# A change to a kernel

A Trainium2 kernel in raw Bass. Each change is traced through the code before it is run; then its result is given, and at the end why.

## The inputs

From the reference program:

~~~python
kernel_name = 'mk_flamingo_gated_d1_seqx_r4_268c7f'
~~~

The reference program's inputs, by name, type and shape:

~~~text
x: float32 [32, 128, 512]
ctx_2048: float32 [32, 128, 512]
g_xattn: float32 [1]
g_ffn: float32 [1]
L0_xattn_q_w: float32 [512, 512]
L0_xattn_q_b: float32 [512]
L0_xattn_k_w: float32 [512, 512]
L0_xattn_k_b: float32 [512]
L0_xattn_v_w: float32 [512, 512]
L0_xattn_v_b: float32 [512]
L0_xattn_k_img_w: float32 [512, 512]
L0_xattn_k_img_b: float32 [512]
L0_xattn_v_img_w: float32 [512, 512]
L0_xattn_v_img_b: float32 [512]
L0_xattn_o_w: float32 [512, 512]
L0_xattn_o_b: float32 [512]
L0_xattn_norm_q_w: float32 [512]
L0_xattn_norm_k_w: float32 [512]
L0_xattn_norm_k_img_w: float32 [512]
L0_ffn_gate_w: float32 [512, 8]
L0_ffn_up_w: float32 [512, 2048]
L0_ffn_down_w: float32 [2048, 512]
L0_ffn_expert_weight: float32 [512, 512]
L0_ffn_ln_gamma: float32 [512]
L0_ffn_ln_beta: float32 [512]
~~~

## The kernel

This version passes the check below. Parts that the changes do not touch are left out, as marked.

~~~python
from contextlib import ExitStack
import concourse.bass as bass
from concourse import mybir
F32 = mybir.dt.float32
F32R = mybir.dt.float32r
ALU = mybir.AluOpType
ACT = mybir.ActivationFunctionType
AX = mybir.AxisListType
P = 128
D = 512
KT = D // P
NH = 16
HD = D // NH
HG = P // HD
NG = NH // HG
EPS_LN = 1e-5
EPS_RMS = 1e-6
DMA = 16
def flamingo_layer(nc, t, out):
# ... lines 20 to 22 left out
    NE = t["gate"].shape[1] // KT
    GB = D // P
    NGRP = NB // GB
    x2_dram = nc.dram_tensor("x2_scratch", [NB, P, D], F32, kind="Internal").ap()
    def at_least(eng, sem, value, apart=False):
        if isinstance(value, int) and value <= 0:
            return
        eng.wait_ge(sem, value)
        if apart and not isinstance(value, int):
            eng.sem_inc(passed[eng], 1)
    with ExitStack() as whole:
        def sem(name):
# ... lines 35 to 45 stand in the diff
        s_tanh = sem("tanh_done")
        s_pow = sem("powers_set")
        def mm3(eng, dst, stat, mov, first=True, last=True):
            n = len(stat)
            for k, ((ah, al), (bh, bl)) in enumerate(zip(stat, mov)):
                eng.matmul(dst, ah, bh, start=first and k == 0, stop=False)
                eng.matmul(dst, ah, bl, start=False, stop=False)
                mm = eng.matmul(dst, al, bh, start=False, stop=last and k == n - 1)
            return mm
        with ExitStack() as ctx:
            W = {n: (sb(ctx, n + "_hi", [P, KT, D], F32R), sb(ctx, n + "_lo", [P, KT, D], F32R))
                 for n in ("wk", "wq", "wv", "wo")}
            bk = sb(ctx, "bk", [P, D])
            bq = sb(ctx, "bq", [P, D])
            bv = sb(ctx, "bv", [P, D])
            tgbo = sb(ctx, "tgbo", [P, D])
            nqk = sb(ctx, "nqk", [P, D])
            xin = [sb(ctx, f"xin{n}", [P, D]) for n in range(2)]
            cin = [sb(ctx, f"cin{n}", [P, D]) for n in range(2)]
            xres = [sb(ctx, f"xres{n}", [P, D]) for n in range(2)]
            x2 = [sb(ctx, f"x2_{n}", [P, D]) for n in range(2)]
            xn = sb(ctx, "xn", [P, D])
# ... lines 68 to 79 stand in the diff
            st6, mv = sb(ctx, "st6", [P, 6]), sb(ctx, "mv", [P, 2])
            var, rstd = sb(ctx, "var", [P, 1]), sb(ctx, "rstd", [P, 1])
# ... lines 82 to 103 stand in the diff
                for b in range(3):
                    slot(b, b % 2)
                with eng.Fori(0, (NB - 6) // 2) as i:
                    for j in range(2):
                        slot(i * 2 + (3 + j), (3 + j) % 2)
                for b in range(NB - 3, NB + 1):
                    slot(b, b % 2)
                if after:
                    after()
            def parity_count(b, par):
# ... lines 114 to 119 stand in the diff
                def load(b, par, src, dst, s):
                    sp.dma_start(dst[par][:, :], src[b]).then_inc(s[par], DMA)
                def before():
                    sp.dma_start(ident[:, :], t["ident"]).then_inc(s_const, DMA)
                    for n in range(2):
                        sp.dma_start(gains[:, n:n + 1], t[("g_xattn", "g_ffn")[n]].broadcast_to([P, 1])).then_inc(s_const, DMA)
# ... lines 126 to 153 stand in the diff
                def after():
                    for n in range(2):
                        sp.wait_ge(st_x2[n], NB // 2 * DMA)
                run(sp, slot, before, after)
            @block.tensor
            def _(pe):
                wk, wq, wv, wo = ([(h[:, k, :], l[:, k, :]) for k in range(KT)] for h, l in (W[n] for n in ("wk", "wq", "wv", "wo")))
                cT = [(cols(cT_hi, k), cols(cT_lo, k)) for k in range(KT)]
                xT = [(cols(xnT_hi, k), cols(xnT_lo, k)) for k in range(KT)]
                def turn(src, dst, s):
                    for k in range(KT):
                        mm = pe.transpose(cols(dst, k), cols(src, k), ident[:, :])
# ... lines 166 to 321 stand in the diff
                def copy(dst, src):
# ... lines 323 to 448 stand in the diff
            feed_forward(nc, ctx, t, out, x2_dram, bank, ident, tanh_g, powers, s_const, n_const, at_least, mm3)
def feed_forward(nc, ctx, t, out, x2_dram, bank, ident, tanh_g, powers, s_const, n_const, at_least, mm3):
    NB = t["x"].shape[0]
    NI = t["down"].shape[1] // D
    NE = t["gate"].shape[1] // KT
    GB = D // P
    NGRP = NB // GB
    def sb(name, shape, dt=F32):
        return ctx.enter_context(nc.sbuf_tensor(name, shape, dt))
    def sem(name):
        return ctx.enter_context(nc.semaphore(name))
    up_hi, up_lo = sb("up_hi", [P, NI, KT * P], F32R), sb("up_lo", [P, NI, KT * P], F32R)
# ... lines 461 to 464 left out
    xT_hi, xT_lo = sb("fxT_hi", [P, KT, D], F32R), sb("fxT_lo", [P, KT, D], F32R)
    hT_hi = [sb(f"hT_hi{n}", [P, D], F32R) for n in range(2)]
    hT_lo = [sb(f"hT_lo{n}", [P, D], F32R) for n in range(2)]
    relu, hid = sb("relu", [P, D]), sb("hid", [P, D])
    xin = [sb(f"fxin{n}", [P, D]) for n in range(2)]
    xn = [sb(f"fxn{n}", [P, D]) for n in range(2)]
    moe = [sb(f"moe{n}", [P, D]) for n in range(2)]
# ... lines 472 to 475 left out
    top, route = sb("top", [P, GB, 8]), sb("route", [P, GB])
    st6, mv, var, rstd = sb("fst6", [P, 6]), sb("fmv", [P, 2]), sb("fvar", [P, 1]), sb("frstd", [P, 1])
# ... lines 478 to 480 left out
    stage = y
    ld_s = [sem(f"ld_s{n}") for n in range(nstage)]
    fh, fl, fcst, ld_g = sem("f_hi"), sem("f_lo"), sem("f_consts"), sem("ld_g")
    ld_x, ld_r, st_o = ([sem(f"f{s}{n}") for n in range(2)] for s in ("ld_x", "ld_r", "st_o"))
    pe_T, pe_G, pe_TG, pe_U, pe_D, pe_E = (sem("fpe_" + n) for n in ("T", "G", "TG", "U", "D", "E"))
    ac_T, ac_G, ac_r, ac_h, ac_m = (sem("fac_" + n) for n in ("T", "G", "r", "h", "m"))
    dv_T, dv_bs, dv_st, dv_top, dv_s, dv_h, dv_l, dv_y, dv_yb, dv_ys, dv_a, dv_o = (
        sem("fdv_" + n) for n in ("T", "bs", "st", "top", "s", "h", "l", "y", "yb", "ys", "a", "o"))
    po_var, po_rs, po_xn, po_r, po_yv, po_ys = (sem("fpo_" + n) for n in ("var", "rs", "xn", "r", "yv", "ys"))
    def run(eng, group, before=None, after=None):
# ... lines 491 to 509 left out
    def _(sp):
# ... lines 511 to 540 left out
        def sp_res(g, j):
            at_least(sp, st_o[j % 2], half(g, j), apart=True)
            sp.dma_start(res[j % 2][:, :], x2_dram[g * GB + j]).then_inc(ld_r[j % 2], DMA)
        def after():
            finish(NGRP - 1)
            for n in range(2):
                sp.wait_ge(st_o[n], (NB // 2 + 1) * DMA)
        run(sp, group, before, after)
    @block.tensor
    def _(pe):
        def turn(g, j):
            at_least(pe, po_xn, g * GB + (j + 1))
            if not (static(g) and g == 0 and j == 0):
                if j:
                    at_least(pe, ac_T, g * GB + j)
                    at_least(pe, dv_T, g * GB + j)
                else:
                    at_least(pe, dv_top, g)
            for k in range(KT):
                mm = pe.transpose(bank[7][:, k * P:(k + 1) * P], xn[j % 2][:, k * P:(k + 1) * P], ident[:, :])
            mm.then_inc(pe_T, 1)
        def upward(g, i):
            if static(g) and g == 0:
                pe.wait_ge(fl, 2 * i + 2)
            if i < 2:
# ... lines 566 to 572 stand in the diff
            if static(g) and g == 0:
                pe.wait_ge(fl, 2 * i + 3)
            at_least(pe, dv_l, g * NI + (i + 1))
            for j in range(GB):
# ... lines 577 to 583 stand in the diff
            if static(g) and g == 0 and j == 0:
                pe.wait_ge(fl, len(pieces) + 1)
            c = slice(j * P, (j + 1) * P)
            if j == 0:
# ... lines 588 to 594 stand in the diff
                turn(0, j)
        def group(g):
            last = static(g) and g == NGRP - 1
            at_least(pe, ac_T, g * GB + GB)
            at_least(pe, dv_T, g * GB + GB)
            at_least(pe, ac_m, g * GB)
            if static(g) and g == 0:
                pe.wait_ge(fl, 1)
            mm3(pe, bank[6][0:NE, :], [(ga_hi[:, k * NE:(k + 1) * NE], ga_lo[:, k * NE:(k + 1) * NE]) for k in range(KT)],
                [(xT_hi[:, k, :], xT_lo[:, k, :]) for k in range(KT)]).then_inc(pe_G, 1)
            upward(g, 0)
            at_least(pe, ac_G, g + 1, apart=True)
            for j in range(GB):
                mm = pe.transpose(bank[7][:, j * NE:(j + 1) * NE], lg[0:NE, j * P:(j + 1) * P], ident[0:NE, 0:NE])
            mm.then_inc(pe_TG, 1)
# ... lines 610 to 613 left out
            if not last:
                turn(g + 1, 0)
            downward(g, NI - 1)
            for j in range(1, GB):
                expert(g, j)
                if not last:
                    turn(g + 1, j)
        run(pe, group, before)
    @block.scalar
    def _(act):
        def copy(dst, src):
# ... lines 625 to 631 stand in the diff
            for n, (_, hi, _) in enumerate(pieces):
                act.wait_ge(ld_s[n % nstage], (n // nstage + 1) * DMA)
                copy(hi, stage[n % nstage][:, :]).then_inc(fh, 1)
                if n < GB:
                    hi_T(0, n)
# ... lines 637 to 643 stand in the diff
        def weigh(g, j):
# ... lines 645 to 651 stand in the diff
            copy(lg[:, :], bank[6][0:NE, :]).then_inc(ac_G, 1)
            for i in range(NI):
                tile_hi(g, i)
# ... lines 655 to 660 left out
    def _(dve):
        def stats(g, j):
            at_least(dve, ld_x[j % 2], half(g, j))
            at_least(dve, po_xn, g * GB + j)
            dve.bn_stats(st6[:, :], xin[j % 2][:, :]).then_inc(dv_bs, 1)
            at_least(dve, dv_bs, g * GB + (j + 1), apart=True)
            dve.bn_aggr(mv[:, :], st6[:, :]).then_inc(dv_st, 1)
# ... lines 668 to 674 stand in the diff
            stats(0, 1)
            dve.wait_ge(ld_g, 3 * DMA)
            dve.tensor_scalar(gamma[:, :], gamma[:, :], tanh_g[:, 1:2], None, ALU.mult).then_inc(fcst, 1)
            dve.tensor_scalar(beta[:, :], beta[:, :], tanh_g[:, 1:2], None, ALU.mult).then_inc(fcst, 1)
            dve.wait_ge(fh, 1)
            dve.tensor_tensor(ga_lo[:, :], ga_raw[:, :], ga_hi[:, :].bitcast(F32), ALU.subtract).then_inc(fl, 1)
            for n, (_, hi, lo) in enumerate(pieces):
                dve.wait_ge(fh, n + 2)
                dve.tensor_tensor(lo, stage[n % nstage][:, :], hi.bitcast(F32), ALU.subtract).then_inc(fl, 1)
# ... lines 684 to 689 left out
        def hidden(g, i):
            at_least(dve, ac_h, g * NI + i)
            at_least(dve, dv_l, g * NI + i)
            at_least(dve, ac_r, g * NI + (i + 1))
            dve.tensor_tensor(hid[:, :], relu[:, :], relu[:, :], ALU.mult).then_inc(dv_h, 1)
            at_least(dve, ac_h, g * NI + (i + 1))
            dve.tensor_tensor(hT_lo[i % 2][:, :], hid[:, :], hT_hi[i % 2][:, :].bitcast(F32), ALU.subtract).then_inc(dv_l, 1)
        def routing(g):
            at_least(dve, pe_TG, g + 1)
            at_least(dve, ac_m, g * GB, apart=True)
            for j in range(GB):
                i = dve.max(top[:, j, :], bank[7][:, j * NE:(j + 1) * NE])
            i.then_inc(dv_top, 1)
            at_least(dve, dv_top, g + 1)
            dve.tensor_tensor(route[:, :], top[:, :, 0], top[:, :, 1], ALU.add).then_inc(dv_s, 1)
# ... lines 705 to 711 stand in the diff
            at_least(dve, dv_yb, g * GB + (j + 1), apart=True)
            dve.bn_aggr(ymv[:, j, :], yst6[:, j, :]).then_inc(dv_ys, 1)
        def result(g, j):
            at_least(dve, dv_ys, g * GB + (j + 1))
            dve.scalar_tensor_tensor(out=y[j][:, :], in0=y[j][:, :], scalar=ymv[:, j, 0:1], in1=gamma[:, :],
                                     op0=ALU.subtract, op1=ALU.mult).then_inc(dv_a, 1)
            at_least(dve, dv_a, g * GB + (j + 1))
            at_least(dve, po_ys, g * GB + (j + 1))
            at_least(dve, po_r, g * GB + (j + 1))
            dve.scalar_tensor_tensor(out=res[j % 2][:, :], in0=y[j][:, :], scalar=yrstd[:, j:j + 1], in1=res[j % 2][:, :],
                                     op0=ALU.mult, op1=ALU.add).then_inc(dv_o, 1)
# ... lines 723 to 749 left out
        def normalise(g, j):
            at_least(pool, dv_st, g * GB + (j + 1), apart=True)
            pool.tensor_scalar(var[:, :], mv[:, 1:2], EPS_LN, None, ALU.add).then_inc(po_var, 1)
            at_least(pool, po_var, g * GB + (j + 1))
            pool.tensor_tensor(rstd[:, :], var[:, :], powers[:, 0:1], ALU.pow).then_inc(po_rs, 1)
            at_least(pool, pe_T, g * GB + (j - 1))
            at_least(pool, po_rs, g * GB + (j + 1), apart=True)
            pool.tensor_scalar(xn[j % 2][:, :], xin[j % 2][:, :], mv[:, 0:1], rstd[:, 0:1], ALU.subtract, ALU.mult).then_inc(po_xn, 1)
# ... lines 758 to 792 left out
    nb = ctxt.shape[0]
# ... lines 794 to 824 left out
~~~

## The check

Each version is built for the chip and then run in the instruction-level simulator with its race detector on. The run must end, and the outputs must be finite and agree with the reference within bounds. A version can fail by a data race, a semaphore race, a deadlock, NaN or inf, wrong values, a read of memory that it has not written, or a refusal by the build. The simulator fills memory that was never written with NaN and refuses most reads of bytes that still belong to an earlier tile. The race detector takes semaphore waits and drains, with what follows from them, as order. Queue order serves between TensorE's matmuls and transposes, except in the row-tile case below; on another engine it does not order a compute instruction's write after an earlier compute instruction's read, whatever the distance. It also counts as data races, when nothing orders them, two engines on one PSUM bank and 32-partition quadrant, reads included; two matmuls from different row tiles of one tiling mode into one bank and quadrant; and two Pool instructions in which different Q7 cores both read or both write the same 16 partitions, the cores being counted from each operand's start partition. A wait on an engine's compute instruction covers its earlier compute instructions. Most reads of SBUF or PSUM bytes last written under another tensor's name are refused, padding included.

## Change 1, to the kernel above

~~~diff
--- before.py
+++ after.py
@@ -35,11 +35,13 @@
             return whole.enter_context(nc.semaphore(name))
         def sb(ctx, name, shape, dt=F32):
             return ctx.enter_context(nc.sbuf_tensor(name, shape, dt))
-        bank = [whole.enter_context(nc.psum_tensor(f"bank{n}", [P, D], F32)) for n in range(8)]
+        wide = whole.enter_context(nc.psum_tensor("wide", [P, NG, D], F32))
+        bank = [wide[:, n, :] for n in range(NG)]
+        bank += [whole.enter_context(nc.psum_tensor(f"bank{n}", [P, D], F32))[:, :] for n in range(NG, 8)]
         ident = sb(whole, "ident", [P, P])
         gains = sb(whole, "gains", [P, 2])
         tanh_g = sb(whole, "tanh_g", [P, 2])
-        powers = sb(whole, "powers", [P, 1 + HG])
+        powers = sb(whole, "powers", [P, 1])
         s_const = sem("constants_loaded")
         n_const = DMA * 3
         passed = {e: sem(f"passed_{n}") for n, e in enumerate((nc.sync, nc.tensor, nc.vector, nc.gpsimd))}
@@ -68,12 +70,12 @@
             xnT_hi, xnT_lo = sb(ctx, "xnT_hi", [P, D], F32R), sb(ctx, "xnT_lo", [P, D], F32R)
             cT_hi, cT_lo = sb(ctx, "cT_hi", [P, D], F32R), sb(ctx, "cT_lo", [P, D], F32R)
             kb, qb, vb = sb(ctx, "kb", [P, D]), sb(ctx, "qb", [P, D]), sb(ctx, "vb", [P, D])
-            kf = sb(ctx, "kf", [P, D])
+            kf, qf = sb(ctx, "kf", [P, D]), sb(ctx, "qf", [P, D])
             junk_k, junk_q = sb(ctx, "junk_k", [P, D]), sb(ctx, "junk_q", [P, D])
             v_hi, v_lo = sb(ctx, "v_hi", [P, D], F32R), sb(ctx, "v_lo", [P, D], F32R)
             qT_hi, qT_lo = sb(ctx, "qT_hi", [P, D], F32R), sb(ctx, "qT_lo", [P, D], F32R)
-            kd_hi = sb(ctx, "kd_hi", [P, NG, HG, P], F32R)
-            kd_lo = sb(ctx, "kd_lo", [P, NG, HG, P], F32R)
+            kT = sb(ctx, "kT", [P, 2, NG, P], F32R)
+            kd = sb(ctx, "kd", [P, 2, NG, HG, P], F32R)
             prob = sb(ctx, "prob", [P, NG, HG * P])
             pT_hi, pT_lo = sb(ctx, "pT_hi", [P, NG, HG * P], F32R), sb(ctx, "pT_lo", [P, NG, HG * P], F32R)
             aT_hi, aT_lo = sb(ctx, "aT_hi", [P, NG, P], F32R), sb(ctx, "aT_lo", [P, NG, P], F32R)
@@ -82,22 +84,27 @@
             ssk, ssq = sb(ctx, "ssk", [P, 1]), sb(ctx, "ssq", [P, 1])
             mk, mq = sb(ctx, "mk", [P, 1]), sb(ctx, "mq", [P, 1])
             rk, rq = sb(ctx, "rk", [P, 1]), sb(ctx, "rq", [P, 1])
-            mx, nb = sb(ctx, "mx", [P, NH]), sb(ctx, "nb", [P, NH])
-            rs, rr = sb(ctx, "rs", [P, NH]), sb(ctx, "rr", [P, NH])
-            stage = [prob[:, :, :].rearrange("p g n -> p (g n)"), kb, ]
+            nmx = sb(ctx, "nmx", [P, NH])
+            rs = sb(ctx, "rs", [P, NH])
+            rr = sb(ctx, "rr", [P, NH])
+            w_stage = [prob[:, :, :], sb(ctx, "w_stage", [P, KT, D])[:, :, :]]
             ld_w, ld_b = [sem(f"ld_w{n}") for n in range(4)], sem("ld_b")
             ld_x, ld_c, ld_r, st_x2 = ([sem(f"{s}{n}") for n in range(2)] for s in ("ld_x", "ld_c", "ld_r", "st_x2_"))
-            wh, wl, cst, kdz = sem("weights_hi"), sem("weights_lo"), sem("row_consts"), sem("kd_zero")
+            wh, wl, cst, kdz, kd_in = sem("weights_hi"), sem("weights_lo"), sem("row_consts"), sem("kd_zero"), sem("kd_in")
             pe_K, pe_Q, pe_Tx, pe_TP, pe_PV, pe_V, pe_Tk, pe_Tq, pe_S, pe_O = (
                 sem("pe_" + n) for n in ("K", "Q", "Tx", "TP", "PV", "V", "Tk", "Tq", "S", "O"))
-            dv_kb, dv_qb, dv_kf, dv_xT, dv_pT, dv_aT, dv_vb, dv_kT, dv_qT, dv_mx, dv_nb, dv_x2, dv_bs, dv_st = (
-                sem("dv_" + n) for n in ("kb", "qb", "kf", "xT", "pT", "aT", "vb", "kT", "qT", "mx", "nb", "x2", "bs", "st"))
+            dv_kb, dv_qb, dv_kf, dv_qf, dv_xT, dv_pT, dv_aT, dv_vb, dv_kT, dv_qT, dv_mx, dv_rr, dv_x2, dv_bs, dv_st, dv_xn = (
+                sem("dv_" + n) for n in ("kb", "qb", "kf", "qf", "xT", "pT", "aT", "vb", "kT", "qT", "mx", "rr", "x2", "bs", "st", "xn"))
             ac_sk, ac_sq, ac_xT, ac_pT, ac_aT, ac_v, ac_kT, ac_qT, ac_c, ac_e = (
                 sem("ac_" + n) for n in ("sk", "sq", "xT", "pT", "aT", "v", "kT", "qT", "c", "e"))
-            po_mk, po_rk, po_mq, po_rq, po_v, po_c, po_r, po_var, po_rs, po_xn, po_rr, po_p = (
-                sem("po_" + n) for n in ("mk", "rk", "mq", "rq", "v", "c", "r", "var", "rs", "xn", "rr", "p"))
+            po_mk, po_rk, po_mq, po_rq, po_v, po_c, po_r, po_var, po_rs, po_p = (
+                sem("po_" + n) for n in ("mk", "rk", "mq", "rq", "v", "c", "r", "var", "rs", "p"))
+            BK, BQ, BTX, BTK, BTQ, BV, BO = (bank[n] for n in (4, 5, 6, 5, 7, 5, 6))
+            BTP = [bank[n] for n in (7, 4, 6, 4)]
             def has(b):
                 return not isinstance(b, int) or 0 <= b < NB
+            def first(b):
+                return isinstance(b, int) and b == 0
             def run(eng, slot, before=None, after=None):
                 if before:
                     before()
@@ -114,6 +121,8 @@
                 return (b - par) // 2 * DMA + DMA if isinstance(b, int) else (b - par) * (DMA // 2) + DMA
             def cols(a, k):
                 return a[:, k * P:(k + 1) * P]
+            def strip(h):
+                return slice(h * HD, (h + 1) * HD)
             block = ctx.enter_context(nc.Block())
             @block.sync
             def _(sp):
@@ -126,28 +135,33 @@
                     load(0, 0, t["x"], xin, ld_x)
                     load(0, 0, t["ctxT"], cin, ld_c)
                     for n, name in enumerate(("wk", "wq", "wv", "wo")):
-                        if n:
-                            sp.wait_ge(wl, n)
-                        sp.dma_start(prob[:, :, :], t[name].rearrange("p (k n) -> p k n", k=KT)).then_inc(ld_w[n], DMA)
-                        if n == 0:
+                        if n >= 2:
+                            sp.wait_ge(wl, n - 1)
+                        sp.dma_start(w_stage[n % 2], t[name].rearrange("p (k n) -> p k n", k=KT)).then_inc(ld_w[n], DMA)
+                        if n == 1:
                             for dst, src in ((bk, "bk"), (bq, "bq"), (bv, "bv"), (tgbo, "bo"), (nqk, "nq"), (junk_k, "nk")):
                                 sp.dma_start(dst[:, :], t[src].broadcast_to([P, D])).then_inc(ld_b, DMA)
                             load(1, 1, t["x"], xin, ld_x)
                             load(1, 1, t["ctxT"], cin, ld_c)
-                    sp.wait_ge(po_xn, 1)
+                    sp.wait_ge(dv_xn, 1)
                     load(2, 0, t["x"], xin, ld_x)
                 def slot(b, par):
                     if has(b) and has(b + 3):
-                        at_least(sp, po_xn, b + 2, apart=True)
+                        at_least(sp, dv_xn, b + 2, apart=True)
                         load(b + 3, 1 - par, t["x"], xin, ld_x)
                     if has(b) and has(b + 2):
                         at_least(sp, ac_c, b + 1, apart=True)
                         at_least(sp, po_c, b + 1, apart=True)
                         load(b + 2, par, t["ctxT"], cin, ld_c)
                     if has(b):
-                        at_least(sp, st_x2[par], parity_count(b - 2, par) if has(b - 2) else 0, apart=True)
                         at_least(sp, dv_x2, b - 1, apart=True)
                         load(b, par, t["x"], xres, ld_r)
+                        if first(b):
+                            sp.wait_ge(kdz, 1)
+                        at_least(sp, ac_kT, b + 1, apart=True)
+                        at_least(sp, dv_kT, b + 1, apart=True)
+                        for h in range(HG):
+                            sp.dma_start(kd[strip(h), :, :, h, :].bitcast(F32), kT[strip(h), :, :, :].bitcast(F32)).then_inc(kd_in, DMA)
                     if has(b - 1):
                         at_least(sp, dv_x2, b, apart=True)
                         sp.dma_start(x2_dram[b - 1], x2[1 - par][:, :]).then_inc(st_x2[1 - par], DMA)
@@ -166,156 +180,186 @@
                     mm.then_inc(s, 1)
                 def turn_x(b):
                     at_least(pe, dv_x2, b - 2)
-                    at_least(pe, po_xn, b + 1)
-                    turn(xn, bank[6], pe_Tx)
+                    at_least(pe, dv_xn, b + 1)
+                    turn(xn, BTX, pe_Tx)
+                def turn_probs(a, b, g):
+                    if g == 0:
+                        at_least(pe, dv_qT, a + 1)
+                    if g == 1 and has(b):
+                        at_least(pe, dv_kb, b + 1)
+                    if g == 2 and has(b + 1):
+                        at_least(pe, dv_xT, b + 2)
+                    if g == 3:
+                        at_least(pe, dv_pT, a * NG + 2)
+                    at_least(pe, po_p, a * NG + (g + 1))
+                    for h in range(HG):
+                        mm = pe.transpose(cols(BTP[g], h), prob[:, g, h * P:(h + 1) * P], ident[:, :])
+                    mm.then_inc(pe_TP, 1)
+                def values(a, g):
+                    if g == 0:
+                        at_least(pe, ac_v, a + 1)
+                        at_least(pe, po_v, a + 1)
+                    at_least(pe, dv_pT, a * NG + (g + 1))
+                    mm = mm3(pe, bank[g], [(cols(v_hi, g), cols(v_lo, g))], [(pT_hi[:, g, :], pT_lo[:, g, :])])
+                    if g == NG - 1:
+                        mm.then_inc(pe_PV, 1)
+                def scores(b):
+                    at_least(pe, dv_qT, b + 1)
+                    at_least(pe, kd_in, (b + 1) * (HG * DMA))
+                    for g in range(NG):
+                        mm3(pe, bank[g], [(cols(qT_hi, g), cols(qT_lo, g))],
+                            [tuple(kd[:, n, g, :, :].rearrange("p h k -> p (h k)") for n in range(2))]).then_inc(pe_S, 1)
                 def before():
                     pe.wait_ge(s_const, n_const)
                     turn_x(0)
                 def slot(b, par):
                     a = b - 1
                     if has(b):
-                        if isinstance(b, int) and b == 0:
-                            pe.wait_ge(wh, 1)
+                        if first(b):
                             pe.wait_ge(wl, 1)
-                        at_least(pe, ac_c, b + 1)
                         at_least(pe, po_c, b + 1)
-                        mm3(pe, bank[4][:, :], cT, wk).then_inc(pe_K, 1)
-                        if isinstance(b, int) and b == 0:
-                            pe.wait_ge(wh, 2)
+                        at_least(pe, dv_pT, a * NG + NG)
+                        mm3(pe, BK, cT, wk).then_inc(pe_K, 1)
+                        if first(b):
                             pe.wait_ge(wl, 2)
-                        at_least(pe, ac_xT, b + 1)
+                        at_least(pe, dv_vb, b)
                         at_least(pe, dv_xT, b + 1)
-                        mm3(pe, bank[5][:, :], xT, wq).then_inc(pe_Q, 1)
+                        mm3(pe, BQ, xT, wq).then_inc(pe_Q, 1)
                         if has(b + 1):
                             turn_x(b + 1)
                     if has(a):
-                        def turn_probs(g):
-                            if g == 0:
-                                at_least(pe, dv_vb, a + 1)
-                            if has(b) and g == 1:
-                                at_least(pe, dv_kb, b + 1)
-                            if has(b) and g == 2:
-                                at_least(pe, dv_qb, b + 1)
-                            if g == 3 and has(b) and has(b + 1):
-                                at_least(pe, ac_xT, b + 2)
-                                at_least(pe, dv_xT, b + 2)
-                            at_least(pe, po_p, a * NG + (g + 1))
-                            for h in range(HG):
-                                mm = pe.transpose(cols(bank[(7, 4, 5, 6)[g]], h), prob[:, g, h * P:(h + 1) * P], ident[:, :])
-                            mm.then_inc(pe_TP, 1)
-                        turn_probs(0)
-                        for g in range(NG):
-                            if g + 1 < NG:
-                                turn_probs(g + 1)
-                            if g == 0:
-                                at_least(pe, ac_v, a + 1)
-                                at_least(pe, po_v, a + 1)
-                            at_least(pe, ac_pT, a * NG + (g + 1))
-                            at_least(pe, dv_pT, a * NG + (g + 1))
-                            mm = mm3(pe, bank[g][:, :], [(cols(v_hi, g), cols(v_lo, g))], [(pT_hi[:, g, :], pT_lo[:, g, :])])
-                        mm.then_inc(pe_PV, 1)
-                    if has(b):
-                        if isinstance(b, int) and b == 0:
-                            pe.wait_ge(wh, 3)
+                        turn_probs(a, b, 0)
+                        turn_probs(a, b, 1)
+                        values(a, 0)
+                    if has(b):
+                        at_least(pe, dv_qb, b + 1)
+                        at_least(pe, dv_kf, b + 1)
+                        turn(kf, BTK, pe_Tk)
+                    if has(a):
+                        turn_probs(a, b, 2)
+                        values(a, 1)
+                    if has(b):
+                        at_least(pe, dv_qf, b + 1)
+                        turn(qf, BTQ, pe_Tq)
+                    if has(a):
+                        turn_probs(a, b, 3)
+                        values(a, 2)
+                        values(a, 3)
+                    if has(b):
+                        if first(b):
                             pe.wait_ge(wl, 3)
-                        mm3(pe, bank[7][:, :], cT, wv).then_inc(pe_V, 1)
-                        at_least(pe, dv_kf, b + 1)
-                        turn(kf, bank[4], pe_Tk)
-                        turn(qb, bank[5], pe_Tq)
-                    if has(a):
-                        at_least(pe, ac_aT, a + 1)
-                        at_least(pe, dv_aT, a + 1)
-                    if has(b):
-                        at_least(pe, ac_kT, b + 1)
                         at_least(pe, dv_kT, b + 1)
-                        at_least(pe, ac_qT, b + 1)
-                        at_least(pe, dv_qT, b + 1)
-                        for g in range(NG):
-                            mm3(pe, bank[g][:, :], [(cols(qT_hi, g), cols(qT_lo, g))],
-                                [(kd_hi[:, g, :, :].rearrange("p h k -> p (h k)"), kd_lo[:, g, :, :].rearrange("p h k -> p (h k)"))]).then_inc(pe_S, 1)
-                    if has(a):
-                        if isinstance(b, int) and a == 0:
-                            pe.wait_ge(wh, 4)
+                        mm3(pe, BV, cT, wv).then_inc(pe_V, 1)
+                    if has(a):
+                        at_least(pe, dv_aT, (a + 1) * HG)
+                    if has(b):
+                        scores(b)
+                    if has(a):
+                        if isinstance(a, int) and a == 0:
                             pe.wait_ge(wl, 4)
-                        mm3(pe, bank[6][:, :], [(aT_hi[:, g, :], aT_lo[:, g, :]) for g in range(NG)], wo).then_inc(pe_O, 1)
+                        mm3(pe, BO, [(aT_hi[:, g, :], aT_lo[:, g, :]) for g in range(NG)], wo).then_inc(pe_O, 1)
                 run(pe, slot, before)
             @block.vector
             def _(dve):
+                def sub(dst, a, hi):
+                    return dve.tensor_tensor(dst, a, hi.bitcast(F32), ALU.subtract)
                 def stats(b, par):
                     at_least(dve, ld_x[par], parity_count(b, par))
                     at_least(dve, po_rs, b)
-                    at_least(dve, po_xn, b)
                     dve.bn_stats(st6[:, :], xin[par][:, :]).then_inc(dv_bs, 1)
+                    at_least(dve, dv_xn, b)
                     at_least(dve, dv_bs, b + 1, apart=True)
                     dve.bn_aggr(mv[:, :], st6[:, :]).then_inc(dv_st, 1)
-                def split_xT(b):
+                def normalise(b, par):
+                    at_least(dve, po_rs, b + 1)
+                    at_least(dve, pe_Tx, b)
+                    dve.tensor_scalar(xn[:, :], xin[par][:, :], mv[:, 0:1], rstd[:, 0:1], ALU.subtract, ALU.mult).then_inc(dv_xn, 1)
+                def lo_xT(b):
                     at_least(dve, ac_xT, b + 1)
-                    dve.tensor_tensor(xnT_lo[:, :], bank[6][:, :], xnT_hi[:, :].bitcast(F32), ALU.subtract).then_inc(dv_xT, 1)
+                    sub(xnT_lo[:, :], BTX, xnT_hi[:, :]).then_inc(dv_xT, 1)
+                def lo_probs(a, g):
+                    at_least(dve, ac_pT, a * NG + (g + 1))
+                    sub(pT_lo[:, g, :], BTP[g], pT_hi[:, g, :]).then_inc(dv_pT, 1)
+                def maxima(b, g):
+                    at_least(dve, pe_S, b * NG + (g + 1))
+                    at_least(dve, ac_e, b * NG + (g + 1) - NG)
+                    dve.tensor_reduce(nmx[:, g * HG:(g + 1) * HG], bank[g].rearrange("p (h k) -> p h k", h=HG),
+                                      AX.X, ALU.max, negate=True).then_inc(dv_mx, 1)
+                def inverse(b, g):
+                    at_least(dve, ac_e, b * NG + (g + 1))
+                    at_least(dve, po_p, b * NG + (g + 1) - NG)
+                    hs = slice(g * HG, (g + 1) * HG)
+                    dve.reciprocal(rr[:, hs], rs[:, hs]).then_inc(dv_rr, 1)
                 def before():
-                    dve.memset(kd_hi[:, :, :, :].bitcast(mybir.dt.uint32), 0).then_inc(kdz, 1)
-                    dve.memset(kd_lo[:, :, :, :].bitcast(mybir.dt.uint32), 0).then_inc(kdz, 1)
                     stats(0, 0)
+                    dve.memset(kd[:, :, :, :, :].bitcast(mybir.dt.uint32), 0).then_inc(kdz, 1)
+                    normalise(0, 0)
                     for n, name in enumerate(("wk", "wq", "wv", "wo")):
                         dve.wait_ge(wh, n + 1)
-                        dve.tensor_tensor(W[name][1][:, :, :], prob[:, :, :], W[name][0][:, :, :].bitcast(F32), ALU.subtract).then_inc(wl, 1)
+                        sub(W[name][1][:, :, :], w_stage[n % 2], W[name][0][:, :, :]).then_inc(wl, 1)
                         if n == 0:
+                            lo_xT(0)
+                        if n == 1:
                             dve.wait_ge(ld_b, 6 * DMA)
                             dve.tensor_tensor(nqk[:, :], nqk[:, :], junk_k[:, :], ALU.mult).then_inc(cst, 1)
                             dve.wait_ge(s_tanh, 1)
                             dve.tensor_scalar(tgbo[:, :], tgbo[:, :], tanh_g[:, 0:1], None, ALU.mult).then_inc(cst, 1)
-                            split_xT(0)
                             stats(1, 1)
+                            normalise(1, 1)
                     dve.wait_ge(cst, 2)
                 def slot(b, par):
                     a = b - 1
+                    if has(a):
+                        for g in range(3):
+                            inverse(a, g)
                     if has(b):
                         at_least(dve, pe_K, b + 1)
-                        dve.tensor_tensor(kb[:, :], bank[4][:, :], bk[:, :], ALU.add).then_inc(dv_kb, 1)
+                        dve.tensor_tensor(kb[:, :], BK, bk[:, :], ALU.add).then_inc(dv_kb, 1)
+                    if has(a):
+                        inverse(a, 3)
+                    if has(b):
                         at_least(dve, pe_Q, b + 1)
-                        dve.tensor_tensor(qb[:, :], bank[5][:, :], bq[:, :], ALU.add).then_inc(dv_qb, 1)
+                        dve.tensor_tensor(qb[:, :], BQ, bq[:, :], ALU.add).then_inc(dv_qb, 1)
                         at_least(dve, po_rk, b + 1)
                         dve.scalar_tensor_tensor(out=kf[:, :], in0=kb[:, :], scalar=rk[:, 0:1], in1=nqk[:, :],
                                                  op0=ALU.mult, op1=ALU.mult).then_inc(dv_kf, 1)
                         if has(b + 1):
-                            split_xT(b + 1)
-                    if has(a):
-                        for g in range(NG):
-                            at_least(dve, ac_pT, a * NG + (g + 1))
-                            dve.tensor_tensor(pT_lo[:, g, :], bank[(7, 4, 5, 6)[g]][:, :], pT_hi[:, g, :].bitcast(F32), ALU.subtract).then_inc(dv_pT, 1)
-                        at_least(dve, ac_aT, a + 1)
+                            lo_xT(b + 1)
+                    if has(a):
+                        lo_probs(a, 0)
+                        lo_probs(a, 1)
+                    if has(b):
+                        at_least(dve, po_rq, b + 1)
+                        dve.tensor_scalar(qf[:, :], qb[:, :], rq[:, 0:1], None, ALU.mult).then_inc(dv_qf, 1)
+                        at_least(dve, ac_kT, b + 1)
+                        sub(kT[:, 1, :, :], BTK.rearrange("p (g k) -> p g k", g=NG), kT[:, 0, :, :]).then_inc(dv_kT, 1)
+                    if has(a):
+                        lo_probs(a, 2)
+                    if has(b):
+                        at_least(dve, ac_qT, b + 1)
+                        sub(qT_lo[:, :], BTQ, qT_hi[:, :]).then_inc(dv_qT, 1)
+                    if has(a):
+                        lo_probs(a, 3)
                         for h in range(HG):
-                            q = slice(h * HD, (h + 1) * HD)
-                            for g in range(NG):
-                                i = dve.tensor_tensor(aT_lo[q, g, :], bank[g][q, h * P:(h + 1) * P], aT_hi[q, g, :].bitcast(F32), ALU.subtract)
-                        i.then_inc(dv_aT, 1)
+                            at_least(dve, ac_aT, a * HG + (h + 1))
+                            sub(aT_lo[strip(h), :, :], wide[strip(h), :, h * P:(h + 1) * P], aT_hi[strip(h), :, :]).then_inc(dv_aT, 1)
                     if has(b):
                         at_least(dve, pe_V, b + 1)
                         at_least(dve, po_v, b)
-                        dve.tensor_tensor(vb[:, :], bank[7][:, :], bv[:, :], ALU.add).then_inc(dv_vb, 1)
-                        at_least(dve, ac_kT, b + 1)
-                        for h in range(HG):
-                            q = slice(h * HD, (h + 1) * HD)
-                            i = dve.tensor_tensor(kd_lo[q, :, h, :], bank[4][q, :].rearrange("p (g k) -> p g k", g=NG),
-                                                  kd_hi[q, :, h, :].bitcast(F32), ALU.subtract)
-                        i.then_inc(dv_kT, 1)
-                        at_least(dve, ac_qT, b + 1)
-                        dve.tensor_tensor(qT_lo[:, :], bank[5][:, :], qT_hi[:, :].bitcast(F32), ALU.subtract).then_inc(dv_qT, 1)
-                        at_least(dve, po_rq, b + 1)
+                        dve.tensor_tensor(vb[:, :], BV, bv[:, :], ALU.add).then_inc(dv_vb, 1)
                         for g in range(NG):
-                            hs = slice(g * HG, (g + 1) * HG)
-                            at_least(dve, pe_S, b * NG + (g + 1))
-                            dve.tensor_reduce(mx[:, hs], bank[g][:, :].rearrange("p (h k) -> p h k", h=HG), AX.X, ALU.max).then_inc(dv_mx, 1)
-                            at_least(dve, dv_mx, b * NG + (g + 1))
-                            dve.tensor_scalar(nb[:, hs], mx[:, hs], rq[:, 0:1], -1.0, ALU.mult, ALU.mult).then_inc(dv_nb, 1)
+                            maxima(b, g)
+                    if has(b) and has(b + 2):
+                        stats(b + 2, par)
                     if has(a):
                         at_least(dve, po_r, a + 1)
                         if has(a - 2):
                             at_least(dve, st_x2[1 - par], parity_count(a - 2, 1 - par))
                         at_least(dve, pe_O, a + 1)
-                        dve.scalar_tensor_tensor(out=x2[1 - par][:, :], in0=bank[6][:, :], scalar=tanh_g[:, 0:1],
+                        dve.scalar_tensor_tensor(out=x2[1 - par][:, :], in0=BO, scalar=tanh_g[:, 0:1],
                                                  in1=xres[1 - par][:, :], op0=ALU.mult, op1=ALU.add).then_inc(dv_x2, 1)
                     if has(b) and has(b + 2):
-                        stats(b + 2, par)
+                        normalise(b + 2, par)
                 run(dve, slot, before)
             @block.scalar
             def _(act):
@@ -323,126 +367,118 @@
                     return act.activation(dst, src, ACT.Copy)
                 def hi_xT(b):
                     at_least(act, pe_Tx, b + 1)
-                    copy(xnT_hi[:, :], bank[6][:, :]).then_inc(ac_xT, 1)
+                    copy(xnT_hi[:, :], BTX).then_inc(ac_xT, 1)
                 def hi_ctx(b, par):
                     at_least(act, ld_c[par], parity_count(b, par))
                     at_least(act, pe_V, b)
                     copy(cT_hi[:, :], cin[par][:, :]).then_inc(ac_c, 1)
+                def hi_probs(a, g):
+                    at_least(act, pe_TP, a * NG + (g + 1))
+                    copy(pT_hi[:, g, :], BTP[g]).then_inc(ac_pT, 1)
+                def exps(b, g):
+                    at_least(act, dv_mx, b * NG + (g + 1))
+                    at_least(act, dv_rr, b * NG + (g + 1) - NG)
+                    for h in range(HG):
+                        n = g * HG + h
+                        i = act.activation(prob[:, g, h * P:(h + 1) * P], cols(bank[g], h), ACT.Exp,
+                                           bias=nmx[:, n:n + 1], scale=1.0, accum_out=rs[:, n:n + 1])
+                    i.then_inc(ac_e, 1)
                 def before():
                     act.wait_ge(s_const, n_const)
                     act.activation(tanh_g[:, :], gains[:, :], ACT.Tanh).then_inc(s_tanh, 1)
                     hi_ctx(0, 0)
                     for n, name in enumerate(("wk", "wq", "wv", "wo")):
                         act.wait_ge(ld_w[n], DMA)
-                        copy(W[name][0][:, :, :], prob[:, :, :]).then_inc(wh, 1)
+                        copy(W[name][0][:, :, :], w_stage[n % 2]).then_inc(wh, 1)
                         if n == 0:
                             hi_xT(0)
-                    act.wait_ge(kdz, 2)
                     act.wait_ge(wl, 4)
                     act.wait_ge(cst, 2)
-                def exps(b, g):
-                    at_least(act, dv_nb, b * NG + (g + 1))
-                    at_least(act, po_rr, b * NG + (g + 1) - NG)
-                    for h in range(HG):
-                        n = g * HG + h
-                        i = act.activation(prob[:, g, h * P:(h + 1) * P], cols(bank[g], h), ACT.Exp,
-                                           bias=nb[:, n:n + 1], scale=rq[:, 0:1], accum_out=rs[:, n:n + 1])
-                    i.then_inc(ac_e, 1)
                 def slot(b, par):
                     a = b - 1
-                    if has(a):
-                        exps(a, 0)
-                        exps(a, 1)
                     if has(b):
                         at_least(act, dv_kb, b + 1)
                         at_least(act, po_mk, b)
                         act.activation(junk_k[:, :], kb[:, :], ACT.Square, accum_out=ssk[:, :]).then_inc(ac_sk, 1)
-                    if has(a):
-                        exps(a, 2)
-                        exps(a, 3)
-                    if has(b):
+                        if has(b + 1):
+                            hi_xT(b + 1)
                         at_least(act, dv_qb, b + 1)
                         at_least(act, po_mq, b)
                         act.activation(junk_q[:, :], qb[:, :], ACT.Square, accum_out=ssq[:, :]).then_inc(ac_sq, 1)
-                        if has(b + 1):
-                            hi_xT(b + 1)
-                    if has(a):
-                        for g in range(NG):
-                            at_least(act, pe_TP, a * NG + (g + 1))
-                            copy(pT_hi[:, g, :], bank[(7, 4, 5, 6)[g]][:, :]).then_inc(ac_pT, 1)
+                    if has(a):
+                        hi_probs(a, 0)
+                        hi_probs(a, 1)
+                    if has(b):
+                        at_least(act, pe_Tk, b + 1)
+                        at_least(act, kd_in, b * (HG * DMA))
+                        copy(kT[:, 0, :, :], BTK.rearrange("p (g k) -> p g k", g=NG)).then_inc(ac_kT, 1)
+                    if has(a):
+                        hi_probs(a, 2)
+                    if has(b):
+                        at_least(act, pe_Tq, b + 1)
+                        copy(qT_hi[:, :], BTQ).then_inc(ac_qT, 1)
+                    if has(a):
+                        hi_probs(a, 3)
                         at_least(act, pe_PV, a + 1)
                         for h in range(HG):
-                            q = slice(h * HD, (h + 1) * HD)
-                            for g in range(NG):
-                                i = copy(aT_hi[q, g, :], bank[g][q, h * P:(h + 1) * P])
-                        i.then_inc(ac_aT, 1)
+                            copy(aT_hi[strip(h), :, :], wide[strip(h), :, h * P:(h + 1) * P]).then_inc(ac_aT, 1)
                     if has(b):
                         at_least(act, dv_vb, b + 1)
                         copy(v_hi[:, :], vb[:, :]).then_inc(ac_v, 1)
-                        at_least(act, pe_Tk, b + 1)
-                        for h in range(HG):
-                            q = slice(h * HD, (h + 1) * HD)
-                            i = copy(kd_hi[q, :, h, :], bank[4][q, :].rearrange("p (g k) -> p g k", g=NG))
-                        i.then_inc(ac_kT, 1)
-                        at_least(act, pe_Tq, b + 1)
-                        copy(qT_hi[:, :], bank[5][:, :]).then_inc(ac_qT, 1)
-                        if has(b + 1):
-                            hi_ctx(b + 1, 1 - par)
+                        for g in range(NG):
+                            exps(b, g)
+                            if g == 0 and has(b + 1):
+                                hi_ctx(b + 1, 1 - par)
                 run(act, slot, before)
             @block.gpsimd
             def _(pool):
+                def power(r, m, got, count, s):
+                    at_least(pool, got, count)
+                    pool.tensor_tensor(r[:, :], m[:, :], powers[:, 0:1], ALU.pow).then_inc(s, 1)
                 def inv_rms(b, ss, m, r, got, s_m, s_r, scale):
                     at_least(pool, got, b + 1, apart=True)
                     pool.tensor_scalar(m[:, :], ss[:, :], scale / D, scale * EPS_RMS, ALU.mult, ALU.add).then_inc(s_m, 1)
-                    at_least(pool, s_m, b + 1)
-                    pool.tensor_tensor(r[:, :], m[:, :], powers[:, 0:1], ALU.pow).then_inc(s_r, 1)
+                    power(r, m, s_m, b + 1, s_r)
                 def lo_ctx(b, par):
                     at_least(pool, ac_c, b + 1)
                     pool.tensor_tensor(cT_lo[:, :], cin[par][:, :], cT_hi[:, :].bitcast(F32), ALU.subtract).then_inc(po_c, 1)
-                def normalise(b, par):
+                def inv_std(b):
+                    at_least(pool, dv_xn, b)
                     at_least(pool, dv_st, b + 1, apart=True)
                     pool.tensor_scalar(var[:, :], mv[:, 1:2], EPS_LN, None, ALU.add).then_inc(po_var, 1)
-                    at_least(pool, po_var, b + 1)
-                    pool.tensor_tensor(rstd[:, :], var[:, :], powers[:, 0:1], ALU.pow).then_inc(po_rs, 1)
-                    at_least(pool, po_rs, b + 1)
-                    at_least(pool, pe_Tx, b, apart=True)
-                    pool.tensor_scalar(xn[:, :], xin[par][:, :], mv[:, 0:1], rstd[:, 0:1], ALU.subtract, ALU.mult).then_inc(po_xn, 1)
+                    power(rstd, var, po_var, b + 1, po_rs)
                 def divide(b, g):
-                    hs = slice(g * HG, (g + 1) * HG)
-                    at_least(pool, ac_e, b * NG + (g + 1))
-                    pool.tensor_tensor(rr[:, hs], rs[:, hs], powers[:, 1:], ALU.pow).then_inc(po_rr, 1)
-                    at_least(pool, po_rr, b * NG + (g + 1))
+                    at_least(pool, dv_rr, b * NG + (g + 1))
                     p = prob[:, g, :].rearrange("p (h k) -> p h k", h=HG)
-                    pool.tensor_tensor(p, p, rr[:, hs].unsqueeze(2).broadcast_to([P, HG, P]), ALU.mult).then_inc(po_p, 1)
+                    r = rr[:, g * HG:(g + 1) * HG].unsqueeze(2).broadcast_to([P, HG, P])
+                    pool.tensor_tensor(p, p, r, ALU.mult).then_inc(po_p, 1)
                 def before():
-                    pool.memset(powers[:, 0:1], -0.5).then_inc(s_pow, 1)
-                    pool.memset(powers[:, 1:], -1.0).then_inc(s_pow, 1)
+                    pool.memset(powers[:, :], -0.5).then_inc(s_pow, 1)
+                    pool.wait_ge(s_pow, 1)
+                    inv_std(0)
                     lo_ctx(0, 0)
-                    pool.wait_ge(s_pow, 2)
-                    normalise(0, 0)
-                    normalise(1, 1)
+                    inv_std(1)
                 def slot(b, par):
                     a = b - 1
                     if has(a):
-                        divide(a, 0)
-                        divide(a, 1)
+                        for g in range(3):
+                            divide(a, g)
                     if has(b):
                         inv_rms(b, ssk, mk, rk, ac_sk, po_mk, po_rk, 1.0)
                     if has(a):
-                        divide(a, 2)
                         divide(a, 3)
                     if has(b):
                         inv_rms(b, ssq, mq, rq, ac_sq, po_mq, po_rq, float(HD))
+                        if first(b):
+                            pool.wait_ge(cst, 2)
+                        at_least(pool, ld_r[par], parity_count(b, par))
+                        pool.tensor_tensor(xres[par][:, :], xres[par][:, :], tgbo[:, :], ALU.add).then_inc(po_r, 1)
                         at_least(pool, ac_v, b + 1)
                         pool.tensor_tensor(v_lo[:, :], vb[:, :], v_hi[:, :].bitcast(F32), ALU.subtract).then_inc(po_v, 1)
                         if has(b + 1):
                             lo_ctx(b + 1, 1 - par)
-                        if isinstance(b, int) and b == 0:
-                            pool.wait_ge(cst, 2)
-                        at_least(pool, ld_r[par], parity_count(b, par))
-                        pool.tensor_tensor(xres[par][:, :], xres[par][:, :], tgbo[:, :], ALU.add).then_inc(po_r, 1)
                         if has(b + 2):
-                            normalise(b + 2, par)
+                            inv_std(b + 2)
                 run(pool, slot, before)
             del block
         with ExitStack() as ctx:
@@ -566,7 +602,7 @@
                 at_least(pe, ac_r, g * NI + (i - 1))
             else:
                 at_least(pe, ac_r, g * NI + (i - 1))
-            mm3(pe, bank[4 + i % 2][:, :],
+            mm3(pe, bank[4 + i % 2],
                 [(up_hi[:, i, k * P:(k + 1) * P], up_lo[:, i, k * P:(k + 1) * P]) for k in range(KT)],
                 [(xT_hi[:, k, :], xT_lo[:, k, :]) for k in range(KT)]).then_inc(pe_U, 1)
         def downward(g, i):
@@ -577,7 +613,7 @@
                 c = slice(j * P, (j + 1) * P)
                 if i == 0:
                     at_least(pe, dv_y, (g - 1) * GB + (j + 1))
-                mm = mm3(pe, bank[j][:, :], [(hT_hi[i % 2][:, c], hT_lo[i % 2][:, c])],
+                mm = mm3(pe, bank[j], [(hT_hi[i % 2][:, c], hT_lo[i % 2][:, c])],
                          [(dn_hi[:, i, :], dn_lo[:, i, :])], first=i == 0, last=i == NI - 1)
             mm.then_inc(pe_D, 1)
         def expert(g, j):
@@ -588,7 +624,7 @@
                 at_least(pe, ac_G, g + 1)
             else:
                 at_least(pe, ac_m, g * GB + j)
-            mm3(pe, bank[6][:, :], [(xT_hi[:, k, c], xT_lo[:, k, c]) for k in range(KT)],
+            mm3(pe, bank[6], [(xT_hi[:, k, c], xT_lo[:, k, c]) for k in range(KT)],
                 [(ex_hi[:, k, :], ex_lo[:, k, :]) for k in range(KT)]).then_inc(pe_E, 1)
         def before():
             for j in range(GB):
@@ -625,7 +661,7 @@
             return act.activation(dst, src, ACT.Copy)
         def hi_T(g, j):
             at_least(act, pe_T, g * GB + (j + 1))
-            copy(xT_hi[:, :, j * P:(j + 1) * P], bank[7][:, :].rearrange("p (k n) -> p k n", k=KT)).then_inc(ac_T, 1)
+            copy(xT_hi[:, :, j * P:(j + 1) * P], bank[7].rearrange("p (k n) -> p k n", k=KT)).then_inc(ac_T, 1)
         def before():
             act.wait_ge(ld_g, 3 * DMA)
             copy(ga_hi[:, :], ga_raw[:, :]).then_inc(fh, 1)
@@ -637,7 +673,7 @@
         def tile_hi(g, i):
             at_least(act, pe_U, g * NI + (i + 1))
             at_least(act, dv_h, g * NI + i)
-            act.activation(relu[:, :], bank[4 + i % 2][:, :], ACT.Relu).then_inc(ac_r, 1)
+            act.activation(relu[:, :], bank[4 + i % 2], ACT.Relu).then_inc(ac_r, 1)
             at_least(act, dv_h, g * NI + (i + 1))
             at_least(act, pe_D, g * NI + (i - 1))
             copy(hT_hi[i % 2][:, :], hid[:, :]).then_inc(ac_h, 1)
@@ -645,7 +681,7 @@
             at_least(act, dv_s, g + 1)
             at_least(act, pe_E, g * GB + (j + 1))
             at_least(act, dv_y, g * GB + (j - 1))
-            act.activation(moe[j % 2][:, :], bank[6][:, :], ACT.Copy, scale=route[:, j:j + 1]).then_inc(ac_m, 1)
+            act.activation(moe[j % 2][:, :], bank[6], ACT.Copy, scale=route[:, j:j + 1]).then_inc(ac_m, 1)
         def group(g):
             last = static(g) and g == NGRP - 1
             at_least(act, pe_G, g + 1)
@@ -668,7 +704,7 @@
         def lo_T(g, j):
             c = slice(j * P, (j + 1) * P)
             at_least(dve, ac_T, g * GB + (j + 1))
-            dve.tensor_tensor(xT_lo[:, :, c], bank[7][:, :].rearrange("p (k n) -> p k n", k=KT),
+            dve.tensor_tensor(xT_lo[:, :, c], bank[7].rearrange("p (k n) -> p k n", k=KT),
                               xT_hi[:, :, c].bitcast(F32), ALU.subtract).then_inc(dv_T, 1)
         def before():
             stats(0, 0)
@@ -705,7 +741,7 @@
         def add(g, j):
             at_least(dve, pe_D, g * NI + NI)
             at_least(dve, ac_m, g * GB + (j + 1))
-            dve.tensor_tensor(y[j][:, :], bank[j][:, :], moe[j % 2][:, :], ALU.add).then_inc(dv_y, 1)
+            dve.tensor_tensor(y[j][:, :], bank[j], moe[j % 2][:, :], ALU.add).then_inc(dv_y, 1)
         def y_stats(g, j):
             at_least(dve, dv_y, g * GB + (j + 1))
             dve.bn_stats(yst6[:, j, :], y[j][:, :]).then_inc(dv_yb, 1)
~~~

### Trace

1. The diff hunk by hunk.
- Allocation: `wide` [P, 4, 512] takes the place of banks 0-3, with `bank[n]` now access patterns; `powers` shrinks to one column.
- Buffers: `qf`, `kT` and `w_stage` are new, `kd` merges `kd_hi`/`kd_lo`, and `nmx` replaces `mx`/`nb`. New semaphores are `kd_in`, `dv_qf`, `dv_rr`, `dv_xn`. Banks are named BK=4, BQ=5, BTX=6, BTK=5, BTQ=7, BV=5, BO=6, BTP=[7,4,6,4].
- SP: weights are double staged, four `kd` DMAs go out per block, and the `st_x2` wait before the `xres` load is gone.
- PE: the slot is reordered into `turn_probs`, `values` and `scores`, with new waits on `dv_pT`, `dv_vb`, `dv_kT`.
- DVE: it takes over normalise, `qf` and the reciprocals, with merged `aT` and `kT` subtractions.
- ACT: the exps move into the slot of their own block; `kT` and `aT` are copied in merged form.
- Pool: normalise is reduced to `inv_std`, and `divide` keeps only the multiply.
- Feed-forward: `bank[n][:, :]` becomes `bank[n]`.

2. Space and shapes. `qf` adds 2 KiB, `kT` 2·4·128·4 = 4 KiB, `w_stage` 8 KiB; `kd` at 16 KiB equals the old pair. The first phase sums to about 178 KiB against roughly 208 KiB usable per the Trainium skill's SBUF page. PSUM is 4 banks in `wide` plus 4 singles, 8 in all. Each matmul output `wide[:, n, :]` is 512 fp32, exactly one bank. This fits.

3. Weight staging. Loads n=0 and n=1 go to `prob` and `w_stage` with no wait. Load n=2 waits `wl` 1, which DVE raises after its subtraction, itself behind `wh` 1, so both readers of stage 0 are finished. Load n=3 waits `wl` 2 likewise. ACT waits `wl` 4 before any exp writes `prob`. Ordered.

4. Could the start-up normalisation race? `stats(1,1)` rewrites `st6` behind `po_rs` 1, which follows `dv_st` 1, the earlier reader. Its `bn_aggr` rewrites `mv` behind `dv_xn` 1. `inv_std(1)` waits `dv_xn` 1 before touching `rstd`. `normalise(1,1)` waits `pe_Tx` 1 before `xn` is overwritten. SP reloads `xin[0]` after `dv_xn` 1. Each reuse has its wait.

5. The `kd` path. SP waits `kdz` 1 once, then `ac_kT` and `dv_kT` at b+1, and sends four DMAs of 16 each. PE asks for `(b + 1) * 64`, the full total, so no partial count is relied on. ACT rewrites `kT[:, 0]` only after `kd_in` reaches b·64. The overwrite of `kd` follows `ac_kT` b+1, which follows `pe_Tk` b+1, behind `scores(b-1)` on PE, whose matmuls complete in program order. Source and destination are both [32, 2, 4, 128], with partitions in dim 0. Sound.

6. Slot 0 by hand, b=0, a=-1.
- PE: `wl` 1, `po_c` 1, then `dv_pT` at -1·4+4 = 0, skipped by `value <= 0`. K goes to bank 4 and Q to bank 5 after `dv_xT` 1. `turn_x(1)` needs `dv_xn` 2, supplied in DVE's `before`.
- DVE: `kb`, `qb`, `kf` after `po_rk` 1, `lo_xT(1)` after `ac_xT` 2, `qf` after `po_rq` 1. PE turns `kf` into 5 after `dv_qb` 1 and `dv_kf` 1, and `qf` into 7.
- V goes into 5 after `dv_kT` 1, so bank 5 has no live reader. Scores wait `dv_qT` 1 and `kd_in` 64. The maxima and exps then run on separate banks as they become ready. ACT's `hi_ctx(1)` waits `pe_V` 1.

Slot 0 therefore drains; `dv_pT` and `pe_TP` are both still 0, because every user of block a is guarded by `has(a)`.

7. Slot 1 by hand, b=1, a=0. The first PE work is K:

`at_least(pe, dv_pT, a * NG + NG)`

`NG` = 16 // 4 = 4, so the value is 0·4+4 = 4. Is `dv_pT` able to be 4 here? Its only increment is `sub(pT_lo[:, g, :], BTP[g], ...).then_inc(dv_pT, 1)` in `lo_probs(a, g)`, called by DVE in slot b for a=b-1. The first four increments are thus `lo_probs(0, 0..3)` in DVE's slot 1.

8. What those increments need. `lo_probs(0, 0)` waits `ac_pT` 1. ACT's `hi_probs(0, 0)` waits `pe_TP` 1. `pe_TP` is incremented only at the end of `turn_probs`, and PE calls `turn_probs(0, 1, 0)` in slot 1 after the K and Q matmuls and `turn_x(2)`. The K matmul is behind the wait for `dv_pT` 4. So PE waits for DVE, DVE for ACT, ACT for PE. DVE is in addition stopped sooner, at `at_least(dve, pe_K, b + 1)` = 2 for `kb`, which the blocked K would raise.

9. Does the indexing admit another reading? `values(a, g)` waits `dv_pT` at a·4+g+1 for the block just transposed, so a·4+4 means all of block a. Completed blocks on entry to slot b run to b-2 and give (b-1)·4 = a·4. The wait asks four more, in slot 1 and every later slot that has a block b. `run` executes slots 0, 1, 2 unrolled, so slot 1 is always met and the value is a plain positive integer.

10. Remaining places. `inverse(0, g)` and `divide(0, g)` in slot 1 can run, since they need only `ac_e`, `dv_rr` and the Pool queue; Pool then stops at `inv_rms` for `ac_sk` 2. The dropped `st_x2` wait on SP is covered by DVE's own wait before writing `x2`. Feed-forward is never reached.

11. Weighing. No unordered pair was found in `before` or slot 0, and the operands look legal. The wait in slot 1 is unsatisfiable on every schedule. The forecast is a hang at the second block's K matmul, with PE, ACT, DVE, Pool and SP all left waiting.

Verdict before the run: it deadlocks (chance of passing: 2 in 100).

### Result

The version deadlocked.

~~~text
DeadlockException: Deadlock detected!
simulate(): machine quiescent with 49 timeline(s) still parked — deadlock:
  core 0 I-1374: parked on SemWait { wait: SyncWait { sync_type: semaphore, id: 125, ant_name: Some("pe_K"), wait_mode: sem_ge_imm, wait_value: Some(2), wait_reg: None }, receive_overhead_ns: 7 }
  core 0 I-2000: parked on SemWait { wait: SyncWait { sync_type: semaphore, id: 135, ant_name: Some("dv_kb"), wait_mode: sem_ge_imm, wait_value: Some(2), wait_reg: None }, receive_overhead_ns: 4 }
  core 0 I-2503: parked on SemWait { wait: SyncWait { sync_type: semaphore, id: 151, ant_name: Some("ac_sk"), wait_mode: sem_ge_imm, wait_value: Some(2), wait_reg: None }, receive_overhead_ns: 35 }
[cut]
~~~

## Trying a fix

Steps 7 to 9 found the cause: DVE parked at `pe_K` 2, ACT at `dv_kb` 2 and Pool at `ac_sk` 2 all hang on slot 1's K. PE's `dv_pT` line is cut off. Bank 4 needs block b-2's splits finished, a count of `a * NG`.

~~~diff
--- before.py
+++ after.py
@@ -219,5 +219,5 @@
                             pe.wait_ge(wl, 1)
                         at_least(pe, po_c, b + 1)
-                        at_least(pe, dv_pT, a * NG + NG)
+                        at_least(pe, dv_pT, a * NG)
                         mm3(pe, BK, cT, wk).then_inc(pe_K, 1)
                         if first(b):
~~~

In slot 1 the count is 0 and the wait is skipped; later it asks for splits of slot b-1, which need nothing from this K. Bank 4's last reader, `lo_probs(b-2, 3)`, stays covered. The risk is a fault in steady state that the hang hid. Following slot 1 and the drain slot through bank, `prob`, `kT` and `mv` reuse finds each wait satisfiable and each reuse ordered. Left-out lines remain unread. Chance of passing: 88 in 100.

The patched version passed the check.

The pass confirms that the count was the fault and that nothing else in the reordered slots fails the check; the patched version was not run on a chip. The patch cures the deadlock and gives up none of the change. From slot 2 on its wait repeats the one before `values(a - 1, 3)`, for `(a - 1) * NG + 4`, so by the printed code dropping the line would also do (untested).

## Why change 1 failed

The rule follows from the code: a wait may count only increments that need nothing the waiting engine issues after it. Before the change K had no `dv_pT` wait. Bank 4's last use in a slot was the turned `kf`, and PE waited for `ac_kT` and `dv_kT` before the scores, ahead of the next K.

A chip would hang too: the Trainium skill's page on debugging hangs names unsatisfiable semaphore waits as a cause (not run).

The trace in hindsight. The trace's forecast was right, and by the real cause. Steps 7 to 9 decided it: the wait of 4 against increments that follow `turn_probs`, and the completed count of a·4, which is exactly the repaired value.

Step 10 is false in part: "`inverse(0, g)` and `divide(0, g)` in slot 1 can run" holds for g = 0 to 2. `inverse(0, 3)` stands after DVE's wait for `pe_K` 2, and `divide(0, 3)` after Pool's `inv_rms` wait for `ac_sk` 2.

The sum of 178 KiB in step 2 recounts correctly over the large buffers.

To carry over. When a software-pipelined slot is reordered, compare each wait's count with the increments that can exist at that point, in every slot from the first where it is not skipped to the last. Check too that none of them depends on work the waiting engine issues later.
